# A change to a kernel

A Trainium2 kernel in Tile. Each change is traced through the code before it is run; then its result is given, and at the end why.

## The kernel

This version passes the check below. Parts that the changes do not touch are left out, as marked.

~~~python
from contextlib import ExitStack
import numpy as np
import concourse.bass as bass
import concourse.tile as tile
from concourse import mybir
from concourse._compat import with_exitstack
F32 = mybir.dt.float32
AF = mybir.ActivationFunctionType
ALU = mybir.AluOpType
AX = mybir.AxisListType
PSUM = bass.MemoryType.PSUM
P = 128
B, S, D = 4, 256, 256
NT = B * S // P
KD = D // P
EPS = 1e-5
MAGIC = 12582912.0
C_ID, C_MASK, C_BLK, C_IND, C_QM, C_END = 0, 128, 512, 640, 648, 652
def constants():
    c = np.zeros((P, C_END), np.float32)
    i = np.arange(P)
    tri = (i[:, None] <= i[None, :]).astype(np.float32)
    c[:, C_ID:C_ID + P] = np.eye(P, dtype=np.float32)
    c[:, C_MASK:C_MASK + 128] = tri
    c[:, C_MASK + 128:C_MASK + 256] = 1.0
    c[:, C_MASK + 256:C_MASK + 384] = tri
    c[:, C_BLK:C_BLK + P] = i[:, None] // 16 == i[None, :] // 16
    c[:, C_IND:C_IND + 8] = i[:, None] // 16 == np.arange(8)[None, :]
    c[:, C_QM:C_QM + 4] = (i[:, None] // 8) % 4 == np.arange(4)[None, :]
    return c
class Net:
    def __init__(self, ctx, tc, a, out):
        self.tc, self.nc, self.a, self.out = tc, tc.nc, a, out
        nc = self.nc
        self.cpool = ctx.enter_context(tc.tile_pool(name="const", bufs=1))
        self.xpool = ctx.enter_context(tc.tile_pool(name="xp", bufs=1))
        self.small = ctx.enter_context(tc.tile_pool(name="small", bufs=4))
        self.c = self.cpool.tile([P, C_END], F32, name="c")
        nc.sync.dma_start(out=self.c, in_=a["consts"])
        self.ident = self.c[:, C_ID:C_ID + P]
        self.mask = self.c[:, C_MASK:C_MASK + 384]
        self.tri = self.c[:, C_MASK:C_MASK + 128]
        self.ones = self.c[:, C_MASK + 128:C_MASK + 256]
        self.eps = self.cpool.tile([P, 1], F32, name="eps")
        nc.gpsimd.memset(self.eps, EPS)
        self.x, self.xT = [], []
        xT = a["xT"].rearrange("(k p) t -> p k t", p=P)
        for b in range(B):
            t = self.xpool.tile([P, KD, S], F32, name=f"xT{b}")
            nc.sync.dma_start(out=t, in_=xT[:, :, b * S:(b + 1) * S])
            self.xT.append(t)
        for t in range(NT):
            xt = self.xpool.tile([P, D], F32, name=f"x{t}")
            nc.scalar.dma_start(out=xt, in_=a["x"][t * P:(t + 1) * P, :])
            self.x.append(xt)
        self.turn, self.w = 0, {}
    def evac(self, out, in_):
        self.turn += 1
        if self.turn % 2:
            self.nc.vector.tensor_copy(out, in_)
        else:
            self.nc.scalar.copy(out, in_)
    def mm(self, out, pairs):
        n = len(pairs)
        for i, (l, r) in enumerate(pairs):
            self.nc.tensor.matmul(out, lhsT=l, rhs=r, start=i == 0, stop=i == n - 1)
    def layernorm(self, ts, res):
        nc, n = self.nc, len(ts)
        st = self.small.tile([P, 8, 6], F32, name="ln_st")
        mv = self.small.tile([P, 8, 2], F32, name="ln_mv")
        rs = self.small.tile([P, 8], F32, name="ln_rs")
        for i in range(n):
            nc.vector.bn_stats(st[:, i, :], res[i])
            nc.vector.bn_aggr(mv[:, i, :], st[:, i, :])
        nc.scalar.activation(rs[:, :n], mv[:, :n, 1], AF.Sqrt, bias=self.eps)
        nc.vector.reciprocal(rs[:, :n], rs[:, :n])
        for i, t in enumerate(ts):
            nc.vector.tensor_scalar(
                self.x[t], res[i], mv[:, i, 0:1], rs[:, i:i + 1], ALU.subtract, ALU.mult
            )
    def transpose_x(self, b, pool, tag):
        nc = self.nc
        ps = pool.tile([P, KD, 2, P], F32, tag=tag, name=f"xtp{b}")
        for k in range(KD):
            for j in range(2):
                nc.tensor.transpose(ps[:, k, j, :], self.x[2 * b + j][:, k * P:(k + 1) * P], self.ident)
        self.evac(self.xT[b].rearrange("p k s -> p (k s)"), ps.rearrange("p k j s -> p (k j s)"))
    def load(self, pool, name, src):
        n, m = src.shape
        k = n // P
        t = pool.tile([P, k, m], F32, name=name)
        self.nc.sync.dma_start(out=t, in_=src.rearrange("(k p) m -> p k m", p=P))
        return t
    def load_row(self, pool, name, src):
        t = pool.tile([P, src.shape[0]], F32, name=name)
        self.nc.sync.dma_start(out=t, in_=src.partition_broadcast(P))
        return t
    def l0_attn(self):
        nc, tc, a = self.nc, self.tc, self.a
        H, DK, DV, M = 16, 64, 128, 64
        HH = 8
        with ExitStack() as ctx:
            wp = ctx.enter_context(tc.tile_pool(name="w0", bufs=1))
            p1 = ctx.enter_context(tc.tile_pool(name="a1", bufs=1))
            p2 = ctx.enter_context(tc.tile_pool(name="a2", bufs=2))
            ps_g = ctx.enter_context(tc.tile_pool(name="a_g", bufs=2, space=PSUM))
            ps_a = ctx.enter_context(tc.tile_pool(name="a_a", bufs=2, space=PSUM))
            ps_k = ctx.enter_context(tc.tile_pool(name="a_k", bufs=1, space=PSUM))
# ... lines 109 to 114 left out
            gnw = wp.tile([P, 1], F32, name="gnw")
            nc.sync.dma_start(out=gnw, in_=a["L0_attn_g_norm_weight"].unsqueeze(1))
            self.load_ssm()
            def bank(name, shape=(512,)):
                return ps_g.tile([P, *shape], F32, tag="g", name=name)
            tok = [slice(t * P, (t + 1) * P) for t in range(2)]
            def project(b, hf):
                xT = self.xT[b]
                E = p2.tile([P, 2, 512], F32, name="E")
# ... lines 124 to 128 left out
                qT = p2.tile([P, 4, S], F32, name="qT")
                kT = p2.tile([P, 4, S], F32, name="kT")
# ... lines 131 to 140 left out
                rz = p2.tile([P, 2, 512], F32, name="rz")
# ... lines 142 to 146 left out
            def causal(lT, rT, h, name):
                r, j = slice(h % 2 * 64, h % 2 * 64 + 64), h // 2
                ps = ps_a.tile([P, 384], F32, tag="a", name="ps_" + name)
                self.mm(ps[:, 0:256], [(lT[r, j, 0:P], rT[r, j, :])])
                self.mm(ps[:, 256:384], [(lT[r, j, P:S], rT[r, j, P:S])])
                sb = p2.tile([P, 384], F32, name=name, bufs=3)
                nc.vector.tensor_mul(sb, ps, self.mask)
                return sb
            def over_i(out0, out1, m, rhs):
                self.mm(out0, [(m[:, 0:128], rhs(0))])
                self.mm(out1, [(m[:, 128:256], rhs(0)), (m[:, 256:384], rhs(1))])
            def attend(b, hf, qT, kT, E, rz):
                xT = self.xT[b]
                ok = [ps_k.tile([P, 512], F32, tag=f"k{t}", name="ok") for t in range(2)]
# ... lines 161 to 165 left out
                ET = p2.tile([P, 4, S], F32, name="ET", bufs=1)
# ... lines 167 to 172 left out
                v = p1.tile([P, 2, HH * DV], F32, name="v")
                gs = p1.tile([P, 2, HH * DV], F32, name="gs")
# ... lines 175 to 184 left out
                rT = p1.tile([P, 4, S], F32, name="rT")
                for t in range(2):
                    e = p2.tile([P, HH, M], F32, name="e")
                    ef = e.rearrange("p h m -> p (h m)")
                    mx = self.small.tile([P, HH], F32, name="mx")
# ... lines 190 to 201 left out
                o = p1.tile([P, 2, HH * DV], F32, name="o")
                ms = self.small.tile([P, 2, HH], F32, name="ms")
                for q4 in range(2):
                    po = [ps_k.tile([P, 4, DV], F32, tag=f"o{t}", name="po") for t in range(2)]
# ... lines 206 to 209 left out
                    for t in range(2):
                        cs = slice(q4 * 512, q4 * 512 + 512)
                        sq = p1.tile([P, 4, DV], F32, name="sq", bufs=2)
# ... lines 213 to 222 left out
            def turn(o, hf, ogT):
                for t in range(2):
                    for j in range(0, HH, 4):
                        ps = bank("ot", (4, P))
                        for i in range(4):
                            nc.tensor.transpose(ps[:, i, :], o[:, t, (j + i) * DV:(j + i + 1) * DV], self.ident)
                        dst = ogT[:, hf * HH + j:hf * HH + j + 4, tok[t]]
                        if j:
                            nc.vector.tensor_scalar(dst, ps, gnw, None, ALU.mult)
                        else:
                            nc.scalar.activation(dst, ps, AF.Copy, scale=gnw)
            units = [(b, hf) for b in range(B) for hf in range(2)]
            ahead = project(*units[0])
            for n, (b, hf) in enumerate(units):
                if hf == 0:
                    ogT = p1.tile([P, H, S], F32, name="ogT")
# ... lines 239 to 245 left out
                for t in range(2):
                    ps = bank("po_", (D,))
                    self.mm(ps, [(ogT[:, h, tok[t]], wo[:, h, :]) for h in range(H)])
                    r = p2.tile([P, D], F32, name="res")
# ... lines 250 to 252 left out
    def l0_xattn(self):
        nc, tc, a = self.nc, self.tc, self.a
        NS, DC, DR = 16, 4, 8
        NL = B * S
        with ExitStack() as ctx:
            p1 = ctx.enter_context(tc.tile_pool(name="s1", bufs=1))
# ... lines 259 to 263 left out
            u, delta, du, y = ([p1.tile([P, NL], F32, name=f"{n}{c}") for c in range(2)] for n in ("u", "dl", "du", "y"))
            xd = p1.tile([DR + 2 * NS, NL], F32, name="xd")
            with tc.tile_pool(name="s_t", bufs=1) as pt, tc.tile_pool(name="s_ps", bufs=2, space=PSUM) as ps1:
                for c in range(2):
                    xp = pt.tile([P, B, S + DC - 1], F32, name=f"xp{c}")
                    nc.gpsimd.memset(xp[:, :, 0:DC - 1], 0.0)
                    for hf in range(2):
                        ps = ps1.tile([P, 2, S], F32, name="xin")
                        self.mm(ps, [(inw[:, 0, c * P:(c + 1) * P], ctxT[:, hf * 512:hf * 512 + 512])])
                        nc.scalar.copy(xp[:, 2 * hf:2 * hf + 2, DC - 1:], ps)
                    acc = pt.tile([P, B, S], F32, name=f"acc{c}")
# ... lines 275 to 278 left out
                for hf in range(2):
                    sl = slice(hf * 512, hf * 512 + 512)
                    ps = ps1.tile([DR + 2 * NS, 512], F32, name="xdp")
                    self.mm(ps, [(xpw[:, c, :], u[c][:, sl]) for c in range(2)])
                    nc.scalar.copy(xd[:, sl], ps)
                for c in range(2):
                    for hf in range(2):
                        sl = slice(hf * 512, hf * 512 + 512)
                        ps = ps1.tile([P, 512], F32, name="dtp")
                        self.mm(ps, [(dtw[:, c * P:(c + 1) * P], xd[0:DR, sl])])
                        ex, ln, rd = (pt.tile([P, 512], F32, name=n, bufs=2) for n in ("ex", "ln", "rd"))
# ... lines 290 to 300 left out
            with tc.tile_pool(name="s_w", bufs=3) as pw, tc.tile_pool(name="s_bc", bufs=2, space=PSUM) as ps2:
                for n in range(NS):
                    bc = []
                    for r0, nm in ((DR, "Bn"), (DR + NS, "Cn")):
                        ps = ps2.tile([P, NL], F32, name=nm)
# ... lines 306 to 310 left out
                    for c in range(2):
                        dA, dB, h = (pw.tile([P, NL], F32, name=nm) for nm in ("dA", "dB", "h"))
# ... lines 313 to 318 left out
            with tc.tile_pool(name="s_o", bufs=2) as po, tc.tile_pool(name="s_op", bufs=2, space=PSUM) as ps3:
                for b in range(B):
                    for c in range(2):
                        g = po.tile([P, S], F32, name="gz")
# ... lines 323 to 325 left out
                for b in range(B):
                    res = []
                    for t in range(2):
                        ps = ps3.tile([P, D], F32, name="yT")
                        for c in range(2):
                            l0 = b * S + t * P
                            nc.tensor.transpose(ps[:, c * P:(c + 1) * P], y[c][:, l0:l0 + P], self.ident)
                        r = po.tile([P, D], F32, name="res_s", bufs=4)
                        nc.vector.tensor_add(r, self.x[2 * b + t], ps)
                        res.append(r)
                    self.layernorm([2 * b, 2 * b + 1], res)
                    self.transpose_x(b, ps3, "xt")
    def l0_ffn(self, wpool):
        nc, tc, a = self.nc, self.tc, self.a
        NE, K, F, G = 64, 6, 176, 8
        W = G * F
        NC = W // P
        with ExitStack() as ctx:
            p1 = ctx.enter_context(tc.tile_pool(name="m1", bufs=1))
            p2 = ctx.enter_context(tc.tile_pool(name="m2", bufs=2))
            ps_g = ctx.enter_context(tc.tile_pool(name="m_g", bufs=2, space=PSUM))
            ps_v = ctx.enter_context(tc.tile_pool(name="m_v", bufs=2, space=PSUM))
            ps_t = ctx.enter_context(tc.tile_pool(name="m_t", bufs=2, space=PSUM))
            ps_o = ctx.enter_context(tc.tile_pool(name="m_o", bufs=2, space=PSUM))
            wr, swg, swv, swo = (self.w[n] for n in ("wr", "swg", "swv", "swo"))
            def lhs(t, k):
                return self.xT[t // 2][:, k, (t % 2) * P:(t % 2) * P + P]
            sc = p1.tile([P, NT, NE], F32, name="sc")
            cw = p1.tile([P, NT, NE], F32, name="cw")
            ps = ps_g.tile([P, NT, NE], F32, tag="g", name="lg")
            for t in range(NT):
                self.mm(ps[:, t, :], [(lhs(t, k), wr[:, k, :]) for k in range(KD)])
            mx = self.small.tile([P, NT], F32, name="rmx")
            nc.vector.tensor_reduce(mx, ps, AX.X, ALU.max)
            nc.vector.tensor_sub(sc, ps, mx.unsqueeze(2).to_broadcast([P, NT, NE]))
            nc.scalar.activation(sc, sc, AF.Exp)
            nc.vector.tensor_reduce(mx, sc, AX.X, ALU.add)
            nc.vector.reciprocal(mx, mx)
            nc.vector.tensor_mul(sc, sc, mx.unsqueeze(2).to_broadcast([P, NT, NE]))
            m8 = self.small.tile([P, NT, 8], F32, name="m8")
            for t in range(NT):
                nc.vector.max(m8[:, t, :], sc[:, t, :])
            eq, pre = (p1.tile([P, NT, NE], F32, name=n) for n in ("eq", "pre"))
            last = m8[:, :, K - 1:K].to_broadcast([P, NT, NE])
            nc.vector.tensor_tensor(cw, sc, last, ALU.is_gt)
            nc.vector.tensor_tensor(eq, sc, last, ALU.is_equal)
            nc.vector.tensor_reduce(mx, cw, AX.X, ALU.add)
            nc.vector.tensor_scalar(mx, mx, -1.0, float(K), ALU.mult, ALU.add)
            for t in range(NT):
                nc.vector.tensor_tensor_scan(pre[:, t, :], self.ones[:, 0:NE], eq[:, t, :], 0.0, ALU.mult, ALU.add)
            nc.vector.tensor_tensor(pre, pre, mx.unsqueeze(2).to_broadcast([P, NT, NE]), ALU.is_le)
            nc.vector.tensor_mul(pre, pre, eq)
            nc.vector.tensor_add(cw, cw, pre)
            nc.vector.tensor_mul(cw, cw, sc)
            def experts(t, wg, wv, wo, ne, weight):
                w = ne * F
                av = p2.tile([P, W], F32, name="av")
                for e0 in range(0, ne, 2):
                    n = min(2, ne - e0) * F
                    sl = slice(e0 * F, e0 * F + n)
                    pg = ps_g.tile([P, 2 * F], F32, tag="g", name="pg")
                    pv = ps_v.tile([P, 2 * F], F32, name="pv")
                    self.mm(pg[:, :n], [(lhs(t, k), wg[:, k, sl]) for k in range(KD)])
                    self.mm(pv[:, :n], [(lhs(t, k), wv[:, k, sl]) for k in range(KD)])
                    sg = p2.tile([P, 2 * F], F32, name="sg", bufs=3)
                    nc.scalar.activation(sg[:, :n], pg[:, :n], AF.Silu)
                    if weight is None:
                        nc.vector.tensor_mul(av[:, sl], sg[:, :n], pv[:, :n])
                        continue
                    for i in range(n // F):
                        e, fs = e0 + i, slice(i * F, (i + 1) * F)
                        nc.vector.scalar_tensor_tensor(
                            av[:, e * F:(e + 1) * F], sg[:, fs], weight[:, e:e + 1], pv[:, fs], ALU.mult, ALU.mult
                        )
                aT = p2.tile([P, NC, P], F32, name="aT")
                cuts = [(i, min(P, w - i * P)) for i in range((w + P - 1) // P)]
                for q in range(0, len(cuts), 4):
                    part = cuts[q:q + 4]
                    pt = ps_t.tile([P, 4, P], F32, tag="t", name="pt")
                    for j, (i, m) in enumerate(part):
                        nc.tensor.transpose(pt[:m, j, :], av[:, i * P:i * P + m], self.ident)
                    if all(m == P for _, m in part):
                        self.evac(aT[:, q:q + len(part), :], pt[:, :len(part), :])
                    else:
                        for j, (i, m) in enumerate(part):
                            self.evac(aT[:m, i, :], pt[:m, j, :])
                po = ps_o.tile([P, D], F32, name="po")
                self.mm(po, [(aT[:m, i, :], wo[:m, i, :]) for i, m in cuts])
                nc.vector.tensor_add(self.x[t], self.x[t], po)
            for t in range(NT):
                experts(t, swg, swv, swo, 1, None)
            for g in range(NE // G):
                wg = wpool.tile([P, KD, W], F32, name="wg")
                wv = wpool.tile([P, KD, W], F32, name="wv")
                wo = wpool.tile([P, NC, D], F32, name="wo")
                for dst, nm in ((wg, "L0_ffn_wg"), (wv, "L0_ffn_wv")):
                    src = a[nm][g * G:(g + 1) * G].rearrange("e (k p) f -> p k e f", p=P)
                    for k in range(KD):
                        nc.sync.dma_start(out=dst[:, k, :].rearrange("p (e f) -> p e f", f=F), in_=src[:, k])
                rows = a["L0_ffn_wo"].rearrange("e f d -> (e f) d")[g * W:(g + 1) * W, :]
                nc.sync.dma_start(out=wo, in_=rows.rearrange("(c p) d -> p c d", p=P))
                for t in range(NT):
                    experts(t, wg, wv, wo, G, cw[:, t, g * G:(g + 1) * G])
                if g in (1, 2):
                    self.ternary(self.w[("cfc", "cpj")[g - 1]], ps_o)
            self.layernorm(list(range(NT)), self.x)
            for b in range(B):
                self.transpose_x(b, ps_t, "t")
    def l1_attn(self):
        nc, tc, a = self.nc, self.tc, self.a
        with ExitStack() as ctx:
            p1 = ctx.enter_context(tc.tile_pool(name="l1", bufs=1))
            p2 = ctx.enter_context(tc.tile_pool(name="l2", bufs=2))
            ps1 = ctx.enter_context(tc.tile_pool(name="l_1", bufs=2, space=PSUM))
            ps2 = ctx.enter_context(tc.tile_pool(name="l_2", bufs=2, space=PSUM))
            names = ("wq1", "wk1", "wv1", "wo1", "bq1", "bk1", "bv1", "bo1")
            wq, wk, wv, wo, bq, bk, bv, bo = (self.w[n] for n in names)
            def elu1(dst, v):
                e = p2.tile([P, 2, D], F32, name="elu_e")
                nc.gpsimd.tensor_scalar(e, v, 0.0, None, ALU.min)
                nc.scalar.activation(e, e, AF.Exp)
                nc.gpsimd.tensor_scalar(v, v, 0.0, None, ALU.max)
                nc.vector.scalar_tensor_tensor(v, e, -1.0, v, ALU.add, ALU.add)
                nc.gpsimd.tensor_scalar(dst, v, 1.0, None, ALU.add)
            for b in range(B):
                xT = self.xT[b]
                ps = ps1.tile([P, 2, S], F32, tag="a", name="q1p")
                for c in range(2):
                    self.mm(ps[:, c, :], [(wq[:, k, c * P:(c + 1) * P], xT[:, k, :]) for k in range(KD)])
                qv = p2.tile([P, 2, S], F32, name="qv")
                for c in range(2):
                    nc.vector.tensor_scalar(qv[:, c, :], ps[:, c, :], bq[:, c:c + 1], None, ALU.add)
                q1 = p2.tile([P, 2, S], F32, name="q1")
                elu1(q1, qv)
                kv = p2.tile([P, 2, D], F32, name="kvv")
                k1 = p2.tile([P, 2, D], F32, name="k1")
                v1 = p2.tile([P, 2, 2, P + 1], F32, name="v1")
                nc.gpsimd.memset(v1[:, :, :, P:P + 1], 1.0)
                for t in range(2):
                    ps = ps1.tile([P, 2, D], F32, tag="a", name="kv1p")
# ... lines 466 to 474 left out
                kvb = p2.tile([P, 2, P + 8], F32, name="kvb")
                for c in range(2):
                    ps = ps2.tile([P, P + 1], F32, tag="b", name="kvp")
# ... lines 478 to 483 left out
                for t in range(2):
                    ps = ps2.tile([P, 2, P + 8], F32, tag="b", name="o1p")
                    for c in range(2):
                        self.mm(ps[:, c, :], [(q1[:, c, t * P:(t + 1) * P], kvb[:, c, :])])
                    den = self.small.tile([P, 2, 8], F32, name="den")
                    nc.vector.tensor_scalar(den, ps[:, :, P:P + 8], 1e-8, None, ALU.add)
                    nc.vector.reciprocal(den, den)
                    o = p2.tile([P, D], F32, name="o1")
# ... lines 492 to 500 left out
    def project(self, o, w, bias, t, pool, ps, tag):
        nc = self.nc
        pt = ps.tile([P, 2, P], F32, tag=tag, name="prt")
        for c in range(2):
            nc.tensor.transpose(pt[:, c, :], o[:, c * P:(c + 1) * P], self.ident)
        oT = pool.tile([P, 2, P], F32, name="oT")
        self.evac(oT, pt)
        pp = ps.tile([P, D], F32, tag=tag, name="prp")
        self.mm(pp, [(oT[:, c, :], w[:, c, :]) for c in range(2)])
        r = pool.tile([P, D], F32, name="res_p", bufs=4)
# ... lines 511 to 513 left out
    def l1_xattn(self):
        nc, tc, a = self.nc, self.tc, self.a
        H, HD = 32, 8
        SCALE = float(np.float32(1.0) / np.sqrt(np.float32(HD)))
        TWO_PI_HI, TWO_PI_LO = 6.28125, float(2 * np.pi - 6.28125)
        with ExitStack() as ctx:
            p1 = ctx.enter_context(tc.tile_pool(name="c1", bufs=1))
            p2 = ctx.enter_context(tc.tile_pool(name="c2", bufs=2))
            p3 = ctx.enter_context(tc.tile_pool(name="c3", bufs=3))
            ps_l = ctx.enter_context(tc.tile_pool(name="c_l", bufs=2, space=PSUM))
            ps_w = ctx.enter_context(tc.tile_pool(name="c_w", bufs=2, space=PSUM))
            ps_o = ctx.enter_context(tc.tile_pool(name="c_o", bufs=1, space=PSUM))
# ... lines 526 to 528 left out
            ang = p1.tile([P, NT, 2, 2], F32, name="ang")
# ... lines 530 to 532 left out
            for shift, nm in ((np.pi / 2, "cos"), (0.0, "sin")):
                v = p1.tile([P, NT * 4], F32, name="v_" + nm)
                r = p1.tile([P, NT * 4], F32, name="r_" + nm)
# ... lines 536 to 543 left out
            def rope(src, t, name):
                raw = p3.tile([P, H, 4, 2], F32, name="raw")
                self.evac(raw.rearrange("p h f i -> p (h f i)"), src)
                dst = p3.tile([P, H, 4, 2], F32, name=name)
                tmp = p3.tile([P, 2, H, 4], F32, name="rtmp")
# ... lines 549 to 557 left out
            def feature_major(src, name):
                pt = ps_o.tile([P, 2, P], F32, tag="o", name=name)
                for c in range(2):
                    nc.tensor.transpose(pt[:, c, :], src[:, c * P:(c + 1) * P], self.ident)
                return pt
            def keys(b):
                kT = p2.tile([P, 2, S], F32, name="kT2")
                v = p2.tile([P, 2, D], F32, name="v2")
                for t in range(2):
                    ps = ps_o.tile([P, 2 * D], F32, tag="o", name="kv2p")
                    l0 = b * S + t * P
                    self.mm(ps, [(ctxT[:, l0:l0 + P], wkv[:, 0, :])])
                    nc.scalar.copy(v[:, t, :], ps[:, D:])
                    kr = rope(ps[:, :D], 2 * b + t, "kr")
                    self.evac(kT[:, :, t * P:(t + 1) * P], feature_major(kr, "ktp"))
                return kT, v
            def queries(t):
                ps = ps_o.tile([P, D], F32, tag="o", name="q2p")
# ... lines 576 to 578 left out
                qT = p2.tile([P, 4, 2, P], F32, name="qT2")
# ... lines 580 to 586 left out
            def scores(g, qT, kT, sums):
                c, r = g // 4, slice(g % 4 * 32, g % 4 * 32 + 32)
                lg = ps_l.tile([P, 4, S], F32, name="lg2")
                for j in range(4):
                    self.mm(lg[:, j, :], [(qT[r, j, c, :], kT[r, c, :])])
                mx = self.small.tile([P, 4], F32, name="mx2")
                nc.vector.tensor_reduce(mx, lg, AX.X, ALU.max)
                nc.vector.tensor_scalar(mx, mx, -SCALE, None, ALU.mult)
                w = p3.tile([P, 4, S], F32, name="w2")
# ... lines 596 to 601 left out
            def values(g, w, v, att):
                wT = []
                for jj in range(0, 4, 2):
                    pw = ps_w.tile([P, 2, 2, P], F32, name="pw")
# ... lines 606 to 608 left out
                    wT.append(p3.tile([P, 2, 2, P], F32, name=f"wT{jj}"))
# ... lines 610 to 620 left out
            def finish(t, sums, att):
                nc.vector.reciprocal(sums, sums)
                o = p2.tile([P, H, HD], F32, name="o2")
                nc.vector.tensor_mul(o, att, sums.unsqueeze(2).to_broadcast([P, H, HD]))
                res[t] = self.project(o.rearrange("p h d -> p (h d)"), wo, bo, t, p2, ps_o, "o")
                if t % 2:
                    self.layernorm([t - 1, t], [res[t - 1], res[t]])
                    self.transpose_x(t // 2, ps_o, "o")
            res, todo = {}, []
            def step():
                for stage in todo:
                    stage.pop(0)()
                while todo and not todo[0]:
                    todo.pop(0)
            for t in range(NT):
# ... lines 636 to 638 left out
                sums = p2.tile([P, H], F32, name="sums")
                cell = {}
                for g in range(8):
                    w = scores(g, qT, kT, sums)
                    def transposes(g=g, w=w, v=v, cell=cell):
                        if g == 0:
                            cell["att"] = ps_o.tile([P, H, HD], F32, tag="att", name="att")
                        cell[g] = values(g, w, v, cell["att"])
                    def products(g=g, t=t, sums=sums, cell=cell):
                        cell[g]()
                        if g == 7:
                            finish(t, sums, cell["att"])
# ... lines 651 to 654 left out
    def l1_ffn(self):
        nc, tc = self.nc, self.tc
        w1, w2 = self.w["cfc"], self.w["cpj"]
        NH = 1024
        with ExitStack() as ctx:
            p2 = ctx.enter_context(tc.tile_pool(name="f2", bufs=2))
            ps_h = ctx.enter_context(tc.tile_pool(name="f_h", bufs=2, space=PSUM))
            ps_t = ctx.enter_context(tc.tile_pool(name="f_t", bufs=2, space=PSUM))
            ps_o = ctx.enter_context(tc.tile_pool(name="f_o", bufs=2, space=PSUM))
            for b in range(B):
                res = []
                for i in range(2):
                    t = 2 * b + i
                    ph = ps_h.tile([P, NH], F32, name="ph")
# ... lines 669 to 671 left out
                    h = p2.tile([P, NH], F32, name="hr")
                    nc.scalar.activation(h, ph, AF.Relu)
                    nc.gpsimd.tensor_mul(h, h, h)
                    xm = self.small.tile([P, 1], F32, name="xm")
                    iv = self.small.tile([P, 1], F32, name="xiv")
# ... lines 677 to 682 left out
                    hT = p2.tile([P, NH // P, P], F32, name="hT")
                    for q in range(0, NH // P, 4):
                        pt = ps_t.tile([P, 4, P], F32, name="fpt")
# ... lines 686 to 688 left out
                    po = ps_o.tile([P, D], F32, name="fpo")
                    self.mm(po, [(hT[:, j, :], w2[:, j, :]) for j in range(NH // P)])
                    r = p2.tile([P, D], F32, name="res_f", bufs=4)
                    nc.vector.scalar_tensor_tensor(r, po, xm, self.x[t], ALU.mult, ALU.add)
                    res.append(r)
                self.layernorm([2 * b, 2 * b + 1], res)
                for i in range(2):
                    t = 2 * b + i
                    nc.sync.dma_start(out=self.out[t * P:(t + 1) * P, :], in_=self.x[t])
    def ternary(self, w, ps_o):
        nc = self.nc
        wf = w.rearrange("p k m -> p (k m)")
        sc = self.small.tile([P, 1], F32, name="tsc")
        iv = self.small.tile([P, 1], F32, name="tiv")
        nc.vector.tensor_reduce(sc, wf, AX.X, ALU.add, apply_absolute_value=True)
        ps = ps_o.tile([P, D], F32, name="po")
        self.mm(ps[:, 0:1], [(self.ones, sc)])
        nc.vector.tensor_scalar(sc, ps[:, 0:1], 1.0 / (P * wf.shape[1]), EPS, ALU.mult, ALU.max)
        nc.vector.reciprocal(iv, sc)
        nc.vector.tensor_scalar(wf, wf, iv, MAGIC, ALU.mult, ALU.add)
        nc.vector.tensor_scalar(wf, wf, MAGIC, 1.0, ALU.subtract, ALU.min)
        nc.vector.tensor_scalar(wf, wf, -1.0, sc, ALU.max, ALU.mult)
    def load_ssm(self):
        a, nc, w, p = self.a, self.nc, self.w, self.cpool
        for name, key in (("inw", "in_proj_wT"), ("xpw", "x_proj_wT"), ("convw", "conv_w"), ("Am", "A_log")):
            w[name] = self.load(p, name, a["L0_xattn_" + key])
        for name, key in (("convb", "conv_b"), ("dtb", "dt_proj_b"), ("Dv", "D")):
            w[name] = self.load(p, name, a["L0_xattn_" + key].unsqueeze(1))
        w["dtw"] = p.tile(list(a["L0_xattn_dt_proj_wT"].shape), F32, name="dtw")
        nc.sync.dma_start(out=w["dtw"], in_=a["L0_xattn_dt_proj_wT"])
        w["ctxT"] = self.load(p, "ctxT", a["ctxT"])
    def load_rest(self, p):
        a, nc, w = self.a, self.nc, self.w
        for name, key in (
            ("wr", "L0_ffn_w_routerT"), ("swg", "L0_ffn_swg"), ("swv", "L0_ffn_swv"),
            ("wq1", "L1_attn_wqT"), ("wk1", "L1_attn_wkT"), ("wv1", "L1_attn_wvT"), ("wo1", "L1_attn_woT"),
            ("wq2", "L1_xattn_Wq"), ("wkv2", "L1_xattn_Wkv"), ("wo2", "L1_xattn_Wout"),
            ("cfc", "L1_ffn_c_fc"), ("cpj", "L1_ffn_c_projT"),
        ):
            w[name] = self.load(p, name, a[key])
        n = a["L0_ffn_swo"].shape[0]
        w["swo"] = p.tile([P, 2, D], F32, name="swo")
        nc.sync.dma_start(out=w["swo"][:, 0, :], in_=a["L0_ffn_swo"][0:P, :])
        nc.sync.dma_start(out=w["swo"][0:n - P, 1, :], in_=a["L0_ffn_swo"][P:n, :])
        for name, key in (("bk1", "L1_attn_bk"), ("bv1", "L1_attn_bv"), ("bo1", "L1_attn_bo"), ("bo2", "L1_xattn_bout")):
            w[name] = self.load_row(p, name, a[key])
        w["bq1"] = p.tile([P, 2], F32, name="bq1")
        nc.sync.dma_start(out=w["bq1"], in_=a["L1_attn_bq"].rearrange("(c p) -> p c", p=P))
        w["pos"] = p.tile([P, NT, 2], F32, name="pos")
        nc.sync.dma_start(out=w["pos"], in_=a["fside_BxSx2_0"].rearrange("(t p) c -> p t c", p=P))
    def run(self):
        tc = self.tc
        self.l0_attn()
        with tc.tile_pool(name="w_l1", bufs=1) as w1p:
            self.load_rest(w1p)
            with tc.tile_pool(name="w_moe", bufs=2) as wm:
                self.l0_xattn()
                self.l0_ffn(wm)
            self.l1_attn()
            self.l1_xattn()
            self.l1_ffn()
@with_exitstack
def decoder(ctx: ExitStack, tc: tile.TileContext, a, out):
    Net(ctx, tc, a, out).run()
def layout(inputs):
    a = {k: np.asarray(v) for k, v in inputs.items()}
    d = {}
    x = a.pop("x").reshape(B * S, D)
    d["x"], d["xT"] = x, x.T
    d["ctxT"] = a.pop("ctx_1024").reshape(B * S, 128).T
    d["fside_BxSx2_0"] = a.pop("fside_BxSx2_0").reshape(B * S, 2)
    for k in (
        "L0_xattn_in_proj_w", "L0_xattn_x_proj_w", "L0_xattn_dt_proj_w", "L0_ffn_w_router",
        "L1_attn_wq", "L1_attn_wk", "L1_attn_wv", "L1_attn_wo", "L1_ffn_c_proj",
    ):
        d[k + "T"] = a.pop(k).T
    d.update(a)
    d["consts"] = constants()
    return {k: np.ascontiguousarray(v) for k, v in d.items()}
def kernel(**inputs):
    import concourse.bacc as bacc
# ... lines 770 to 772 left out
    for name, v in layout(inputs).items():
        arrays[f"in_{name}"] = v
        aps[name] = nc.dram_tensor(f"in_{name}", v.shape, mybir.dt.from_np(v.dtype), kind="ExternalInput").ap()
    out = nc.dram_tensor("out_0", (B * S, D), F32, kind="ExternalOutput").ap()
    with tile.TileContext(nc) as tc:
        decoder(tc, aps, out)
    r = run_bass_kernel_spmd(nc, [arrays], core_ids=[0])
    return r.results[0]["out_0"].reshape(B, S, D)
~~~

## The check

Each version is built for the chip and then run in the instruction-level simulator with its race detector on. The run must end, and the outputs must be finite and agree with the reference within bounds. A version can fail by a data race, a semaphore race, a deadlock, NaN or inf, wrong values, a read of memory that it has not written, or a refusal by the build. The simulator fills memory that was never written with NaN and refuses most reads of bytes that still belong to an earlier tile. Tile gives a tile its slot at its first write; tiles of one tag take their slots in the order in which the code first writes them, while other ready work may be reordered; a deadlock over slots is found when the kernel is built.

## Change 1, to the kernel above

~~~diff
--- before.py
+++ after.py
@@ -15,7 +15,7 @@
 KD = D // P
 EPS = 1e-5
 MAGIC = 12582912.0
-C_ID, C_MASK, C_BLK, C_IND, C_QM, C_END = 0, 128, 512, 640, 648, 652
+C_ID, C_MASK, C_BLK, C_IND, C_QM, C_EXP, C_END = 0, 128, 512, 640, 648, 652, 781
 def constants():
     c = np.zeros((P, C_END), np.float32)
     i = np.arange(P)
@@ -27,6 +27,9 @@
     c[:, C_BLK:C_BLK + P] = i[:, None] // 16 == i[None, :] // 16
     c[:, C_IND:C_IND + 8] = i[:, None] // 16 == np.arange(8)[None, :]
     c[:, C_QM:C_QM + 4] = (i[:, None] // 8) % 4 == np.arange(4)[None, :]
+    c[:, C_EXP:C_EXP + 64] = np.arange(64)
+    c[:, C_EXP + 64:C_EXP + 128] = np.arange(64) * P
+    c[:, C_EXP + 128] = i
     return c
 class Net:
     def __init__(self, ctx, tc, a, out):
@@ -54,6 +57,15 @@
             nc.scalar.dma_start(out=xt, in_=a["x"][t * P:(t + 1) * P, :])
             self.x.append(xt)
         self.turn, self.w = 0, {}
+        dram = ctx.enter_context(tc.tile_pool(name="dram", bufs=1, space=bass.MemoryType.DRAM))
+        self.MAXOV = B * S * 6 // P - 1
+        self.xs, self.ys = (dram.tile([(64 + self.MAXOV) * P, D], F32, name=n) for n in ("xs", "ys"))
+        zero = self.xpool.tile([P, 4, D], F32, name="zero")
+        nc.gpsimd.memset(zero, 0.0)
+        for z, e0 in ((self.xs, 0), (self.ys, 64)):
+            for e in range(e0, 64 + self.MAXOV, 4):
+                n = min(4, 64 + self.MAXOV - e)
+                nc.scalar.dma_start(out=z.rearrange("(e p) d -> p e d", p=P)[:, e:e + n, :], in_=zero[:, 0:n, :])
     def evac(self, out, in_):
         self.turn += 1
         if self.turn % 2:
@@ -337,24 +349,32 @@
                     self.transpose_x(b, ps3, "xt")
     def l0_ffn(self, wpool):
         nc, tc, a = self.nc, self.tc, self.a
-        NE, K, F, G = 64, 6, 176, 8
-        W = G * F
-        NC = W // P
+        NE, K, F, G = 64, 6, 176, 4
+        FH = F // 2
+        NOV, MAXOV = 4, self.MAXOV
+        U32 = mybir.dt.uint32
         with ExitStack() as ctx:
             p1 = ctx.enter_context(tc.tile_pool(name="m1", bufs=1))
             p2 = ctx.enter_context(tc.tile_pool(name="m2", bufs=2))
+            p3 = ctx.enter_context(tc.tile_pool(name="m3", bufs=3))
+            pg = ctx.enter_context(tc.tile_pool(name="mg", bufs=12))
             ps_g = ctx.enter_context(tc.tile_pool(name="m_g", bufs=2, space=PSUM))
-            ps_v = ctx.enter_context(tc.tile_pool(name="m_v", bufs=2, space=PSUM))
             ps_t = ctx.enter_context(tc.tile_pool(name="m_t", bufs=2, space=PSUM))
             ps_o = ctx.enter_context(tc.tile_pool(name="m_o", bufs=2, space=PSUM))
             wr, swg, swv, swo = (self.w[n] for n in ("wr", "swg", "swv", "swo"))
-            def lhs(t, k):
-                return self.xT[t // 2][:, k, (t % 2) * P:(t % 2) * P + P]
-            sc = p1.tile([P, NT, NE], F32, name="sc")
-            cw = p1.tile([P, NT, NE], F32, name="cw")
-            ps = ps_g.tile([P, NT, NE], F32, tag="g", name="lg")
+            xs, ys = self.xs, self.ys
+            e_row = self.c[:, C_EXP:C_EXP + NE]
+            e_base = self.c[:, C_EXP + NE:C_EXP + 2 * NE]
+            iota_p = self.c[:, C_EXP + 2 * NE:C_EXP + 2 * NE + 1]
+            def over_tiles(v):
+                return v.unsqueeze(1).to_broadcast([P, NT, NE])
+            sc, cw, eq, pre, key = (p1.tile([P, NT, NE], F32, name=n) for n in ("sc", "cw", "eq", "pre", "key"))
+            sel = p1.tile([P, NT + 1, NE], F32, name="sel")
+            selc = p1.tile([P, NT + 1, NE], F32, name="selc")
+            ps = ps_t.tile([P, NT, NE], F32, tag="t", name="lg")
             for t in range(NT):
-                self.mm(ps[:, t, :], [(lhs(t, k), wr[:, k, :]) for k in range(KD)])
+                sl = slice((t % 2) * P, (t % 2) * P + P)
+                self.mm(ps[:, t, :], [(self.xT[t // 2][:, k, sl], wr[:, k, :]) for k in range(KD)])
             mx = self.small.tile([P, NT], F32, name="rmx")
             nc.vector.tensor_reduce(mx, ps, AX.X, ALU.max)
             nc.vector.tensor_sub(sc, ps, mx.unsqueeze(2).to_broadcast([P, NT, NE]))
@@ -365,71 +385,165 @@
             m8 = self.small.tile([P, NT, 8], F32, name="m8")
             for t in range(NT):
                 nc.vector.max(m8[:, t, :], sc[:, t, :])
-            eq, pre = (p1.tile([P, NT, NE], F32, name=n) for n in ("eq", "pre"))
+            s = sel[:, 0:NT, :]
             last = m8[:, :, K - 1:K].to_broadcast([P, NT, NE])
-            nc.vector.tensor_tensor(cw, sc, last, ALU.is_gt)
+            nc.vector.tensor_tensor(s, sc, last, ALU.is_gt)
             nc.vector.tensor_tensor(eq, sc, last, ALU.is_equal)
-            nc.vector.tensor_reduce(mx, cw, AX.X, ALU.add)
+            nc.vector.tensor_reduce(mx, s, AX.X, ALU.add)
             nc.vector.tensor_scalar(mx, mx, -1.0, float(K), ALU.mult, ALU.add)
             for t in range(NT):
                 nc.vector.tensor_tensor_scan(pre[:, t, :], self.ones[:, 0:NE], eq[:, t, :], 0.0, ALU.mult, ALU.add)
             nc.vector.tensor_tensor(pre, pre, mx.unsqueeze(2).to_broadcast([P, NT, NE]), ALU.is_le)
             nc.vector.tensor_mul(pre, pre, eq)
-            nc.vector.tensor_add(cw, cw, pre)
-            nc.vector.tensor_mul(cw, cw, sc)
-            def experts(t, wg, wv, wo, ne, weight):
-                w = ne * F
-                av = p2.tile([P, W], F32, name="av")
-                for e0 in range(0, ne, 2):
-                    n = min(2, ne - e0) * F
-                    sl = slice(e0 * F, e0 * F + n)
-                    pg = ps_g.tile([P, 2 * F], F32, tag="g", name="pg")
-                    pv = ps_v.tile([P, 2 * F], F32, name="pv")
-                    self.mm(pg[:, :n], [(lhs(t, k), wg[:, k, sl]) for k in range(KD)])
-                    self.mm(pv[:, :n], [(lhs(t, k), wv[:, k, sl]) for k in range(KD)])
-                    sg = p2.tile([P, 2 * F], F32, name="sg", bufs=3)
-                    nc.scalar.activation(sg[:, :n], pg[:, :n], AF.Silu)
-                    if weight is None:
-                        nc.vector.tensor_mul(av[:, sl], sg[:, :n], pv[:, :n])
-                        continue
-                    for i in range(n // F):
-                        e, fs = e0 + i, slice(i * F, (i + 1) * F)
-                        nc.vector.scalar_tensor_tensor(
-                            av[:, e * F:(e + 1) * F], sg[:, fs], weight[:, e:e + 1], pv[:, fs], ALU.mult, ALU.mult
-                        )
-                aT = p2.tile([P, NC, P], F32, name="aT")
-                cuts = [(i, min(P, w - i * P)) for i in range((w + P - 1) // P)]
-                for q in range(0, len(cuts), 4):
-                    part = cuts[q:q + 4]
-                    pt = ps_t.tile([P, 4, P], F32, tag="t", name="pt")
-                    for j, (i, m) in enumerate(part):
-                        nc.tensor.transpose(pt[:m, j, :], av[:, i * P:i * P + m], self.ident)
-                    if all(m == P for _, m in part):
-                        self.evac(aT[:, q:q + len(part), :], pt[:, :len(part), :])
-                    else:
-                        for j, (i, m) in enumerate(part):
-                            self.evac(aT[:m, i, :], pt[:m, j, :])
-                po = ps_o.tile([P, D], F32, name="po")
-                self.mm(po, [(aT[:m, i, :], wo[:m, i, :]) for i, m in cuts])
-                nc.vector.tensor_add(self.x[t], self.x[t], po)
+            nc.vector.tensor_add(s, s, pre)
+            nc.gpsimd.memset(selc[:, 0, :], 0.0)
             for t in range(NT):
-                experts(t, swg, swv, swo, 1, None)
+                nc.vector.tensor_add(selc[:, t + 1, :], selc[:, t, :], sel[:, t, :])
+            count = ps_o.tile([P, NE], F32, tag="o", name="count")
+            self.mm(count, [(self.ones, selc[:, NT, :])])
+            n_e, more, upto, past = (p1.tile([P, NE], F32, name=n) for n in ("n_e", "more", "upto", "past"))
+            nc.vector.tensor_copy(n_e, count)
+            nc.vector.tensor_scalar(more, n_e, 1.0 / P, -1.0 / P - 255.0 / 512.0, ALU.mult, ALU.add)
+            nc.vector.tensor_scalar(more, more, MAGIC, MAGIC, ALU.add, ALU.subtract)
+            nc.vector.tensor_scalar(more, more, 0.0, None, ALU.max)
+            nc.vector.tensor_tensor_scan(upto, self.ones[:, 0:NE], more, 0.0, ALU.mult, ALU.add)
+            nc.vector.tensor_sub(past, upto, more)
+            rank = ps_t.tile([P, NT, NE], F32, tag="t", name="rank")
+            self.mm(rank, [(self.ones, selc[:, 0:NT, :]), (self.tri, s)])
+            away = p1.tile([P, NE], F32, name="away")
+            nc.vector.scalar_tensor_tensor(away, past, float(P), e_base, ALU.mult, ALU.subtract)
+            nc.vector.tensor_scalar(away, away, float((NE - 1) * P), None, ALU.add)
+            nc.vector.scalar_tensor_tensor(key, rank, float(P), over_tiles(away), ALU.is_gt, ALU.mult)
+            nc.vector.tensor_tensor(pre, rank, over_tiles(e_base), ALU.add)
+            nc.vector.tensor_add(key, key, pre)
+            nc.vector.tensor_mul(key, key, s)
+            k8 = self.small.tile([P, NT, 8], F32, name="k8")
+            rows = self.small.tile([P, NT, 8], U32, name="rows")
+            for t in range(NT):
+                nc.vector.max(k8[:, t, :], key[:, t, :])
+            nc.vector.tensor_scalar(rows[:, :, 0:K], k8[:, :, 0:K], -1.0, None, ALU.add)
+            puts = []
+            for t in range(NT):
+                for j in range(K):
+                    put = nc.gpsimd.indirect_dma_start(
+                        out=xs, out_offset=bass.IndirectOffsetOnAxis(ap=rows[:, t, j:j + 1], axis=0),
+                        in_=self.x[t], in_offset=None,
+                    )
+                    for other in puts:
+                        tc.declare_no_dep(put.ins, other.ins, reason="rows of their own")
+                    puts.append(put)
+            def find(i):
+                one, tmp = (p2.tile([P, NE], F32, name=n) for n in ("one", "one_t"))
+                f = p2.tile([P, 1], F32, name="found")
+                at = p2.tile([P, 2], U32, name="at")
+                nc.vector.tensor_scalar(tmp, past, float(i), None, ALU.is_le)
+                nc.vector.scalar_tensor_tensor(one, upto, float(i), tmp, ALU.is_gt, ALU.mult)
+                nc.vector.tensor_mul(one, one, e_row)
+                nc.vector.tensor_reduce(f, one, AX.X, ALU.add)
+                nc.vector.tensor_scalar(at[:, 0:1], f, float(P), iota_p, ALU.mult, ALU.add)
+                nc.vector.tensor_scalar(at[:, 1:2], f, float(FH), iota_p, ALU.mult, ALU.add)
+                return at
+            def hidden(sg, gv, n):
+                nc.scalar.activation(sg[:, 0:n], gv[:, 0:n, 0:F], AF.Silu)
+                nc.vector.tensor_mul(sg[:, 0:n], sg[:, 0:n], gv[:, 0:n, F:2 * F])
+            def turned(h, n):
+                ph = ps_t.tile([FH, 4, P], F32, tag="t", name="ph")
+                for i in range(n):
+                    for f in range(2):
+                        nc.tensor.transpose(ph[:, 2 * i + f, :], h[:, i, f * FH:(f + 1) * FH], self.ident)
+                hT = p3.tile([FH, 4, P], F32, name="hT")
+                self.evac(hT[:, 0:2 * n, :], ph[:, 0:2 * n, :])
+                return hT
+            def experts(xg, ws):
+                n = len(xg)
+                px = ps_t.tile([P, 2, KD, P], F32, tag="t", name="px")
+                for i in range(n):
+                    for k in range(KD):
+                        nc.tensor.transpose(px[:, i, k, :], xg[i][:, k * P:(k + 1) * P], self.ident)
+                xT = p3.tile([P, 2, KD, P], F32, name="xgT")
+                self.evac(xT[:, 0:n], px[:, 0:n])
+                gv = ps_g.tile([P, 2, 512], F32, tag="g", name="gv")
+                for i in range(n):
+                    self.mm(gv[:, i, 0:2 * F], [(xT[:, i, k, :], ws[i][0][:, k * 2 * F:(k + 1) * 2 * F]) for k in range(KD)])
+                h = p3.tile([P, 2, F], F32, name="h")
+                hidden(h, gv, n)
+                hT = turned(h, n)
+                py = ps_o.tile([P, 2, D], F32, tag="o", name="py")
+                for i in range(n):
+                    self.mm(py[:, i, :], [(hT[:, 2 * i + f, :], ws[i][1][:, f * D:(f + 1) * D]) for f in range(2)])
+                return py
+            res = []
+            for b in range(B):
+                gv = ps_g.tile([P, 2, 512], F32, tag="g", name="gvs")
+                for i in range(2):
+                    lhs = [self.xT[b][:, k, i * P:(i + 1) * P] for k in range(KD)]
+                    self.mm(gv[:, i, 0:F], [(lhs[k], swg[:, k, :]) for k in range(KD)])
+                    self.mm(gv[:, i, F:2 * F], [(lhs[k], swv[:, k, :]) for k in range(KD)])
+                h = p3.tile([P, 2, F], F32, name="h")
+                hidden(h, gv, 2)
+                hT = turned(h, 2)
+                py = ps_o.tile([P, 2, D], F32, tag="o", name="pys")
+                for i in range(2):
+                    self.mm(py[:, i, :], [(hT[:, 2 * i + f, :], swo[:, f, :]) for f in range(2)])
+                for i in range(2):
+                    r = p1.tile([P, D], F32, name=f"res{2 * b + i}")
+                    nc.vector.tensor_add(r, self.x[2 * b + i], py[:, i, :])
+                    res.append(r)
+            lists, lists_y = (z.rearrange("(e p) d -> p e d", p=P) for z in (xs, ys))
             for g in range(NE // G):
-                wg = wpool.tile([P, KD, W], F32, name="wg")
-                wv = wpool.tile([P, KD, W], F32, name="wv")
-                wo = wpool.tile([P, NC, D], F32, name="wo")
-                for dst, nm in ((wg, "L0_ffn_wg"), (wv, "L0_ffn_wv")):
-                    src = a[nm][g * G:(g + 1) * G].rearrange("e (k p) f -> p k e f", p=P)
-                    for k in range(KD):
-                        nc.sync.dma_start(out=dst[:, k, :].rearrange("p (e f) -> p e f", f=F), in_=src[:, k])
-                rows = a["L0_ffn_wo"].rearrange("e f d -> (e f) d")[g * W:(g + 1) * W, :]
-                nc.sync.dma_start(out=wo, in_=rows.rearrange("(c p) d -> p c d", p=P))
-                for t in range(NT):
-                    experts(t, wg, wv, wo, G, cw[:, t, g * G:(g + 1) * G])
+                es = slice(g * G, (g + 1) * G)
+                wgv = wpool.tile([P, G, KD * 2 * F], F32, name="wgv")
+                wo = wpool.tile([FH, G, 2 * D], F32, name="wo")
+                nc.sync.dma_start(out=wgv, in_=a["L0_ffn_wgv"].rearrange("(e p) f -> p e f", p=P)[:, es, :])
+                nc.sync.dma_start(out=wo, in_=a["L0_ffn_wo"].rearrange("(e p) f -> p e f", p=FH)[:, es, :])
+                xg = p3.tile([P, G, D], F32, name="xg")
+                nc.sync.dma_start(out=xg, in_=lists[:, es, :])
+                y = p3.tile([P, G, D], F32, name="y")
+                for q in range(0, G, 2):
+                    py = experts([xg[:, q + i, :] for i in range(2)], [(wgv[:, q + i, :], wo[:, q + i, :]) for i in range(2)])
+                    self.evac(y[:, q:q + 2, :], py)
+                nc.scalar.dma_start(out=lists_y[:, es, :], in_=y)
                 if g in (1, 2):
                     self.ternary(self.w[("cfc", "cpj")[g - 1]], ps_o)
-            self.layernorm(list(range(NT)), self.x)
+            def beyond(i):
+                at = find(i)
+                def fetch(out, src, idx):
+                    nc.gpsimd.indirect_dma_start(
+                        out=out, out_offset=None, in_=src, in_offset=bass.IndirectOffsetOnAxis(ap=idx, axis=0)
+                    )
+                xg = p2.tile([P, D], F32, name="xg_o")
+                wgv = p2.tile([P, KD * 2 * F], F32, name="wgv_o")
+                wo = p2.tile([FH, 2 * D], F32, name="wo_o")
+                y = p2.tile([P, D], F32, name="y_o")
+                nc.sync.dma_start(out=xg, in_=lists[:, NE + i, :])
+                fetch(wgv, a["L0_ffn_wgv"], at[:, 0:1])
+                fetch(wo, a["L0_ffn_wo"], at[0:FH, 1:2])
+                py = experts([xg], [(wgv, wo)])
+                self.evac(y, py[:, 0, :])
+                nc.scalar.dma_start(out=lists_y[:, NE + i, :], in_=y)
+            for i in range(NOV):
+                beyond(i)
+            n_more = self.small.tile([P, 1], mybir.dt.int32, name="n_more")
+            nc.vector.tensor_copy(n_more, upto[:, NE - 1:NE])
+            with tc.If(nc.values_load(n_more[0:1, 0:1], min_val=0, max_val=MAXOV) > NOV):
+                for i in range(NOV, MAXOV):
+                    beyond(i)
+            wj = self.small.tile([P, NT, 8], F32, name="wj")
+            nc.vector.tensor_mul(cw, sc, s)
+            for j in range(K):
+                nc.vector.tensor_tensor(eq, key, k8[:, :, j:j + 1].to_broadcast([P, NT, NE]), ALU.is_equal)
+                nc.vector.tensor_mul(eq, eq, cw)
+                nc.vector.tensor_reduce(wj[:, :, j], eq, AX.X, ALU.add)
+            for t in range(NT):
+                for j in range(K):
+                    got = pg.tile([P, D], F32, name="got")
+                    nc.gpsimd.indirect_dma_start(
+                        out=got, out_offset=None, in_=ys,
+                        in_offset=bass.IndirectOffsetOnAxis(ap=rows[:, t, j:j + 1], axis=0),
+                    )
+                    nc.vector.scalar_tensor_tensor(res[t], got, wj[:, t, j:j + 1], res[t], ALU.mult, ALU.add)
             for b in range(B):
+                self.layernorm([2 * b, 2 * b + 1], res[2 * b:2 * b + 2])
                 self.transpose_x(b, ps_t, "t")
     def l1_attn(self):
         nc, tc, a = self.nc, self.tc, self.a
@@ -701,7 +815,7 @@
         sc = self.small.tile([P, 1], F32, name="tsc")
         iv = self.small.tile([P, 1], F32, name="tiv")
         nc.vector.tensor_reduce(sc, wf, AX.X, ALU.add, apply_absolute_value=True)
-        ps = ps_o.tile([P, D], F32, name="po")
+        ps = ps_o.tile([P, D], F32, tag="o", name="po")
         self.mm(ps[:, 0:1], [(self.ones, sc)])
         nc.vector.tensor_scalar(sc, ps[:, 0:1], 1.0 / (P * wf.shape[1]), EPS, ALU.mult, ALU.max)
         nc.vector.reciprocal(iv, sc)
@@ -726,10 +840,9 @@
             ("cfc", "L1_ffn_c_fc"), ("cpj", "L1_ffn_c_projT"),
         ):
             w[name] = self.load(p, name, a[key])
-        n = a["L0_ffn_swo"].shape[0]
-        w["swo"] = p.tile([P, 2, D], F32, name="swo")
-        nc.sync.dma_start(out=w["swo"][:, 0, :], in_=a["L0_ffn_swo"][0:P, :])
-        nc.sync.dma_start(out=w["swo"][0:n - P, 1, :], in_=a["L0_ffn_swo"][P:n, :])
+        n = a["L0_ffn_swo"].shape[0] // 2
+        w["swo"] = p.tile([n, 2, D], F32, name="swo")
+        nc.sync.dma_start(out=w["swo"], in_=a["L0_ffn_swo"].rearrange("(f p) d -> p f d", p=n))
         for name, key in (("bk1", "L1_attn_bk"), ("bv1", "L1_attn_bv"), ("bo1", "L1_attn_bo"), ("bo2", "L1_xattn_bout")):
             w[name] = self.load_row(p, name, a[key])
         w["bq1"] = p.tile([P, 2], F32, name="bq1")
@@ -762,6 +875,10 @@
         "L1_attn_wq", "L1_attn_wk", "L1_attn_wv", "L1_attn_wo", "L1_ffn_c_proj",
     ):
         d[k + "T"] = a.pop(k).T
+    g, v, o = (a.pop("L0_ffn_" + k) for k in ("wg", "wv", "wo"))
+    gv = np.concatenate([g, v], axis=2).reshape(64, 2, 128, -1)
+    d["L0_ffn_wgv"] = gv.transpose(0, 2, 1, 3).reshape(64 * 128, -1)
+    d["L0_ffn_wo"] = o.reshape(64, 2, 88, -1).transpose(0, 2, 1, 3).reshape(64 * 88, -1)
     d.update(a)
     d["consts"] = constants()
     return {k: np.ascontiguousarray(v) for k, v in d.items()}
~~~

### Trace

1. Diff, in order.
- Constants: `C_END` goes from 652 to 781. The new columns are expert ids 0..63, ids*128 and the partition index.
- `Net.__init__`: DRAM tiles `xs` and `ys`, a `zero` tile, and zeroing DMAs on the scalar queue.
- `l0_ffn` setup: `G` 8→4; new pools m3 (3 bufs) and mg (12); m_v dropped. Routing now builds `sel`, `selc`, `rank`, `key`, `rows`.
- Scatter: 48 indirect puts into `xs` with `declare_no_dep`.
- Shared expert, 16 groups, `beyond` tiles, a `tc.If`, 48 gathers, then layernorm per batch.
- `ternary`: its PSUM tile moves to tag "o".
- `load_rest`/`layout`: `swo` becomes [88,2,256]; `wg`+`wv` are packed as `L0_ffn_wgv`; `wo` is repacked.

2. DRAM zeroing. `MAXOV = 1024*6/128 - 1` = 47, so each list has 111 blocks. For `xs`, e = 0, 4, ..., 108, and the last trip has n = min(4, 3) = 3, so all blocks are covered. For `ys` the loop covers 64..110. Are `ys` blocks 0..63 written before the gathers? `nc.scalar.dma_start(out=lists_y[:, es, :], in_=y)` runs for g = 0..15, four blocks each: all 64.

3. PSUM. `gv` [P,2,512] is two banks, times two bufs: 4. Tag "t": lg 8*64 = 512 fp32, rank the same, px 2*2*128 = 512, ph 512, xt 512, one bank each, times two: 2. Tag "o": py 512, count 64, po 256, times two: 2. The total is 8 banks, and no ninth arises because `ternary` now names `tag="o"`.

4. SBUF during `l0_ffn`, bytes per partition.
- const: c 3136 (padded), eps 32, ssm weights and ctxT about 6720: 9888.
- xp: 8192 + 8192 + zero 4096 = 20480.
- small, printed tags: 1696*4 = 6784.
- w_l1: wr 512, swg/swv 2816, four l1 weights 8192, three xattn weights 6144, cfc/cpj 16384, swo 2048, rows 4096, rest 96: 40288.
- w_moe: (11264+8192)*2 = 38912.
- m1: 10240 + 4608 + 1280 + 8192 = 24320.
- m2: 7488*2 = 14976.
- m3: (2048+2048+1408+4096+4096)*3 = 41088.
- mg: 12288.

The sum is 209024. The Trainium skill's SBUF page gives about 208 KiB usable, which leaves about 3,800. Some widths are inferred, and small tags in left-out lines cost 128 bytes each for a 32-byte tile, so more than twenty would be needed to break it. It fits on what is printed, narrowly. In `l0_attn` the growth is about 4.5 KiB; its weights stand in left-out lines and the total cannot be formed.

5. Routing arithmetic. `s` is above-last plus the first ties, six per token as before. `selc[:, t+1] = selc[:, t] + sel[:, t]` starts from a memset slice, so slices 0..8 are all written. `rank` = ones times earlier tiles plus `tri` times own tile. `tri[k,m]` is k<=m, so the rank is inclusive and 1-based.

`more`: for n=128, 1 - 0.0078 - 0.498 = 0.494 rounds to 0. For n=129, 0.502 rounds to 1. For n=256, 1.494 gives 1; n=0 gives -1 and is clamped to 0. The add and subtract of MAGIC sit in one instruction; does the rounding survive? The skill's VectorE page gives fp32 compute, each slice a full fp32 ALU, so the intermediate is an fp32 value.

6. Rows. For rank r <= 128, `key - 1 = 128e + r - 1`. For r = 129, key = 129 + 128e + (128*past - 128e + 63*128), so the row is 128*(64+past): the first row of overflow block `past`. Third block of one expert: r = 257 gives 128*(65+past), consistent with `more` = 2. Keys are distinct and positive for chosen experts and 0 elsewhere, so `max` returns six real keys in columns 0..5. All stay below 111*128 = 14208, exact in fp32. Overflow blocks: 6144 choices over 128 per block, and each overflowing expert keeps its first 128, so no more than 47. No index leaves the list.

7. Are the 48 puts safe without mutual order? A repeated destination would be a fault. Step 6 gives each (token, expert) its own row, so the declared pairs touch different bytes. `declare_no_dep` names put against put only; the zeroing before and the `lists` reads after are not named. Whether each put stays in the history seen by those reads is builder behaviour that the printed lines do not decide. `self.x[t]` is not rewritten until the final `layernorm`, a tracked write after read.

8. `find`. For i inside an expert's range, `past <= i` and `upto > i` single out one expert. For i beyond the total, `found` is 0: expert 0's weights meet zero rows, and y is 0. Gather rows: f*128+p lies under 8192, and f*88+p with p<88 under 5632, via `at[0:FH, 1:2]`. Both columns of `at` are written first. `xs` rows never scattered are zero, so no NaN arises.

9. Layouts. `gv.transpose(0, 2, 1, 3)` makes row (e,p) hold k=0 then k=1, each 352 wide with g then v. The matmul takes `k*2F:(k+1)*2F` and `hidden` splits at F: agreed. `wo` row (e,p<88) holds f=0,1 of 256, and `hT[:, 2i+f]` has 88 partitions: agreed, as does `swo` rearranged with p=88. The transpose input h is [128,88] and its output [88,128]. The N=352 outputs start at multiples of 512 fp32, inside one bank. For n=1, only `gv[:, 0:1]` and `px[:, 0:1]` are read, all written.

10. Several start groups share a bank in `py`, `lg` and the shared `gv`. The skill's PSUM page warns that a second `first_mm` harms only a group still open. Here `self.mm` ends each pair list before the next begins, and the regions are disjoint.

11. Operand rules. `tensor_mul(sg, sg, gv)`, `rank` with `away`, and `rank` with `e_base` have one PSUM input each. GpSimd touches only SBUF (memsets) and DMA. Indirect DMAs issue from gpsimd, as the DMA page requires. No DMA casts: float rows move as float, and the index writes to uint32 are done by VectorE.

12. Slots. Order per pair is px, gv, ph, py, each read before the second next of its tag: xgT releases px, h releases gv, hT releases ph, y releases py. `y` has three bufs released by its store; `got` has twelve, each consumed at once by its `scalar_tensor_tensor`. In the `tc.If`, 43 `beyond` calls reuse m2 slots whose users are earlier or inside. No cycle shows. The condition reads `n_more`, written from `upto` just before, with bound 47; if the block is skipped, the `ys` overflow rows that its calls would store remain zero and no `rows` entry needs them.

13. Combination. `wj[:, :, j]` picks `cw` where key equals the j-th key, the same j whose row is gathered. `res[t]` starts as x plus shared output, gains six weighted rows, then goes to layernorm: the same sum as before.

14. Weighing. No certain fault is met. The riskiest new access is the unordered scatter into `xs`, closed for overlap by the distinct rows from `nc.vector.tensor_scalar(rows[:, :, 0:K], k8[:, :, 0:K], -1.0, None, ALU.add)`. Remaining doubt lies in how dependencies survive `declare_no_dep` and in the narrow SBUF margin. The forecast is that the version passes.

Verdict before the run: it passes the check (chance of passing: 70 in 100).

### Result

The version passed the check.

## Why change 1 passed

A near version was refused by the build:

~~~text
ValueError: Not enough space for pool "m_o" with 8 kb per partition, max_allocated=0 in MemoryType.PSUM. There was 2 banks left
  Pool allocated at kernel.py:364
  line 904, in kernel: decoder(tc, aps, out)
~~~

From that version to this one (the hunks that bear on the fault; 8 others are left out):

~~~diff
--- before.py
+++ after.py
@@ -825,5 +816,5 @@
         iv = self.small.tile([P, 1], F32, name="tiv")
         nc.vector.tensor_reduce(sc, wf, AX.X, ALU.add, apply_absolute_value=True)
-        ps = ps_o.tile([P, D], F32, name="po")
+        ps = ps_o.tile([P, D], F32, tag="o", name="po")
         self.mm(ps[:, 0:1], [(self.ones, sc)])
         nc.vector.tensor_scalar(sc, ps[:, 0:1], 1.0 / (P * wf.shape[1]), EPS, ALU.mult, ALU.max)
~~~

The tightest place is PSUM, where every bank is used. The Trainium skill's PSUM page gives 8 banks of 2 KiB per partition. `gv` is [P, 2, 512] fp32, two banks, and `bufs=2` makes `m_g` four. Tag "t" in `m_t` takes two banks, so two remain for `m_o`.

`count`, `pys` and `py` all carry `tag="o"`, one bank at most in each of two slots. `ternary` allocates from the same pool, and `ps_o.tile([P, D], F32, tag="o", name="po")` puts its tile in those slots.

The near version had that line without `tag="o"`. Its tile then formed a second tag, so `m_o` held two tags times two bufs, four banks. The message says the same: "8 kb per partition" wanted, "2 banks left". No other line of the shown change alters the tags of `m_o`.

The untagged line also stands in the passing kernel. There `experts` allocated `po` with the same name and without a tag, and `m_g`, `m_v`, `m_t` and `m_o` at two banks each make 8. That kernel builds, so the two `po` tiles must have shared one tag. Once the new code used "o", only the explicit tag kept them together. The deciding rules are bank capacity, from the skill page, and slots per tag, borne out by the message.

On a chip. No chip run of this version is shown, and a pass in the simulator leaves that open.

The trace in hindsight. Step 3 decided it: four, two and two banks, with `ternary` held to the pool by `tag="o"`, which is exactly where the near version broke. One figure in step 4 is short: the growth of about 4.5 KiB in `l0_attn` covers `zero` and the wider `c`, but leaves out the new tags `k8`, `rows`, `n_more` and `wj` of `small`, a pool open from the start, 800 bytes times four bufs. Recounted: 47 overflow blocks, 111 blocks per list and 43 calls in the `tc.If` agree with the printed code, and the terms of step 4 add up to 209024 bytes.

Step 4 rested on inferred widths and left-out small tags; the result settles that SBUF fits, including the `l0_attn` total it could not form. Step 7 left the handling of `declare_no_dep` to the builder; the pass settles that for the check's run. Step 14 named the scatter as riskiest, while the near version's run points to the PSUM tag.

To carry over. When a change renames the tags in a full PSUM pool, list every function that receives that pool, helpers such as `ternary` included, and count banks as the sum over distinct tags of the tag's bufs times the banks of its largest tile.
